# A change to a kernel

A Trainium2 kernel in Tile. Each change is traced through the code before it is run; then its result is given, and at the end why.

## The inputs

From the reference program:

~~~python
kernel_name = 'mk_vit_tower_d2_tok_img256_9cb0e7'
~~~

The reference program's inputs, by name, type and shape:

~~~text
x: float32 [4, 3, 224, 224]
L0_tok_ln1_g: float32 [192]
L0_tok_ln1_b: float32 [192]
L0_tok_W1: float32 [192, 256]
L0_tok_b1: float32 [256]
L0_tok_ln2_g: float32 [256]
L0_tok_ln2_b: float32 [256]
L0_tok_Wp1: float32 [256, 256]
L0_tok_bp1: float32 [256]
L0_tok_lnp_g: float32 [256]
L0_tok_lnp_b: float32 [256]
L0_tok_Wp2: float32 [256, 256]
L0_tok_bp2: float32 [256]
L0_attn_gamma: float32 [256]
L0_attn_beta: float32 [256]
L0_attn_Wq: float32 [256, 256]
L0_attn_Wk: float32 [256, 256]
L0_attn_Wv: float32 [256, 256]
L0_attn_Wg: float32 [256, 256]
L0_attn_bg: float32 [256]
L0_attn_Wo: float32 [256, 256]
L0_attn_bo: float32 [256]
L0_ffn_router_w1: float32 [256, 128]
L0_ffn_router_b1: float32 [128]
L0_ffn_router_w2: float32 [128, 6]
L0_ffn_router_b2: float32 [6]
L0_ffn_expert_w1: float32 [6, 256, 256]
L0_ffn_expert_b1: float32 [6, 256]
L0_ffn_expert_w2: float32 [6, 256, 256]
L0_ffn_expert_b2: float32 [6, 256]
L0_ffn_expert_w3: float32 [6, 256, 256]
L0_ffn_expert_b3: float32 [6, 256]
L1_attn_W_qkv: float32 [256, 768]
L1_attn_b_qkv: float32 [768]
L1_attn_W_out: float32 [256, 256]
L1_attn_b_out: float32 [256]
L1_ffn_sW1: float32 [256, 256]
L1_ffn_sb1: float32 [256]
L1_ffn_sW2: float32 [256, 128]
L1_ffn_sb2: float32 [128]
L1_ffn_sW3: float32 [128, 256]
L1_ffn_sb3: float32 [256]
L1_ffn_eW1: float32 [4, 256, 128]
L1_ffn_eb1: float32 [4, 128]
L1_ffn_eW2: float32 [4, 128, 64]
L1_ffn_eb2: float32 [4, 64]
L1_ffn_eW3: float32 [4, 64, 256]
L1_ffn_eb3: float32 [4, 256]
L1_ffn_gW: float32 [256, 4]
L1_ffn_gb: float32 [4]
~~~

## The kernel

This version passes the check below. Parts that the changes do not touch are left out, as marked.

~~~python
import math
from contextlib import ExitStack
import concourse.bass as bass
import concourse.tile as tile
from concourse import mybir
from concourse.masks import make_identity
from concourse._compat import with_exitstack
F32 = mybir.dt.float32
I32 = mybir.dt.int32
AF = mybir.ActivationFunctionType
ALU = mybir.AluOpType
AX = mybir.AxisListType
P = 128
TT = 112
NI = 4
TPI = 7
NT = NI * TPI
SEQ = TPI * TT
TOK = NI * SEQ
REP = 3
D = 256
# ... lines 22 to 26 left out
GT = 4
GN = GT * TT
HALF = SEQ // 2
E0 = 6
E1 = 4
BLK = 256
NBLK = (2 * TOK - E0) // BLK + E0
NEARLY = -(-(2 * 2 * SEQ - E0 * (BLK - 1)) // BLK)
QMAX = -(-TOK // BLK)
CAP = QMAX * BLK
DUMMY = E0 * CAP
XROWS = DUMMY + BLK
EW = 6 * D + 4
# ... lines 40 to 42 left out
def tile_vit_tower(ctx: ExitStack, tc: tile.TileContext, a: dict, out: bass.AP):
    nc = tc.nc
    const = ctx.enter_context(tc.tile_pool(name="const", bufs=1))
    res = ctx.enter_context(tc.tile_pool(name="res", bufs=1))
    small = ctx.enter_context(tc.tile_pool(name="small", bufs=3))
    layer0 = ctx.enter_context(ExitStack())
    wts = layer0.enter_context(tc.tile_pool(name="wts", bufs=1))
    psum = ctx.enter_context(tc.tile_pool(name="psum", bufs=7, space=bass.MemoryType.PSUM))
    psum_s = ctx.enter_context(tc.tile_pool(name="psum_s", bufs=1, space=bass.MemoryType.PSUM))
# ... lines 52 to 80 left out
    for n in (E0, E1):
# ... lines 82 to 86 left out
    before = const.tile([TT, TT], F32, tag="before", name="before")
# ... lines 88 to 91 left out
    base0 = const.tile([TT, E0], F32, tag="base0", name="base0")
    for e in range(E0):
        nc.vector.memset(base0[:, e : e + 1], float(CAP * e))
    NQ = QMAX * E0
    table = const.tile([1, 4, NQ], F32, tag="table", name="table")
    for q in range(QMAX):
        nc.vector.memset(table[:, 0, q * E0 : (q + 1) * E0], float(BLK * q))
    by_e = table.rearrange("r k (q e) -> r k q e", e=E0)
    for e in range(E0):
        for k, v in ((1, CAP * e - DUMMY), (2, EW * e), (3, D * e)):
# ... lines 102 to 114 left out
    rows = {}
    plan = []
    def want(key, src, n, width=P):
        rows[key] = sum(k for _, k, _ in plan)
# ... lines 119 to 127 left out
    want("eb1_0", a["L0_ffn_expert_b1"].rearrange("e (r p) -> (e r) p", p=P), 2 * E0)
    want("eb2_0", a["L0_ffn_expert_b2"].rearrange("e (r p) -> (e r) p", p=P), 2 * E0)
    want("eb1_1", a["L1_ffn_eb1"], E1)
    want("eb2_1", a["L1_ffn_eb2"].rearrange("(r i) k -> r (i k)", i=2), E1 // 2)
# ... lines 132 to 138 left out
    cols = const.tile([P, nrows], F32, tag="cols", name="cols")
    def col(key, i=0, n=P):
        return cols[:n, rows[key] + i : rows[key] + i + 1]
    def col2(key):
        return cols[:, rows[key] : rows[key] + 2]
    def spread(pool, key, src, eng=nc.gpsimd):
        n = src.shape[0]
        t = pool.tile([TT, n], F32, tag=key, name=key)
        eng.dma_start(out=t, in_=src.partition_broadcast(TT))
        return t
    def weight(pool, key, src, p=P, eng=nc.sync):
        k, n = src.shape
        t = pool.tile([p, k // p, n], F32, tag=key, name=key)
        eng.dma_start(out=t, in_=src.rearrange("(c p) n -> p c n", p=p))
        return t
    attention = ctx.enter_context(ExitStack())
    attw = attention.enter_context(tc.tile_pool(name="attw", bufs=1, side="right"))
    vT = attw.tile([P, 2, TOK], F32, tag="vT", name="vT")
    norm = [None]
    attr = attention.enter_context(tc.tile_pool(name="attr", bufs=2, side="right"))
    front = ctx.enter_context(ExitStack())
    tokw = front.enter_context(tc.tile_pool(name="tokw", bufs=2, side="right"))
    tok = ctx.enter_context(ExitStack())
    tokp = tok.enter_context(tc.tile_pool(name="tok", bufs=1))
# ... lines 163 to 165 left out
    for b in range(NI):
# ... lines 167 to 172 left out
    nc.scalar.dma_start(out=ln1[:1], in_=a["L0_tok_ln1_g"].unsqueeze(0))
    nc.scalar.dma_start(out=ln1[1:], in_=a["L0_tok_ln1_b"].unsqueeze(0))
# ... lines 175 to 177 left out
    dram = ctx.enter_context(tc.tile_pool(name="dram", bufs=1, space=bass.MemoryType.DRAM))
    xrows = dram.tile([XROWS, D], F32, tag="xrows", name="xrows")
    yrows = dram.tile([XROWS, D], F32, tag="yrows", name="yrows")
    b1 = spread(tokp, "b1", a["L0_tok_b1"])
# ... lines 182 to 189 left out
    Wk = weight(attw, "Wk", a["L0_attn_Wk"])
    Wv = weight(attw, "Wv", a["L0_attn_Wv"])
    bo = spread(attw, "bo", a["L0_attn_bo"])
    Wq = weight(attw, "Wq", a["L0_attn_Wq"])
    Wg = weight(attw, "Wg", a["L0_attn_Wg"])
    Wo = weight(attw, "Wo", a["L0_attn_Wo"])
    rw1 = weight(wts, "rw1", a["L0_ffn_router_w1"])
    rw2 = wts.tile([P, E0], F32, tag="rw2", name="rw2")
    nc.sync.dma_start(out=rw2, in_=a["L0_ffn_router_w2"])
    rb2 = spread(wts, "rb2", a["L0_ffn_router_b2"])
# ... lines 200 to 252 left out
    def mm_rows(tiles, xT, w, name, chunks=2):
        pm = ps_tile(name)[:TT].rearrange("p (t d) -> p t d", t=2)
        for i, t in enumerate(tiles):
# ... lines 256 to 260 left out
    def over(vec, n):
        return vec.unsqueeze(1).to_broadcast([TT, n, vec.shape[1]])
# ... lines 263 to 267 left out
    pT = tokp.tile([P, 2, NI * HP, HP], F32, tag="pT", name="pT")
    def turn_patches(k):
        for c in range(2):
# ... lines 271 to 278 left out
            nc.scalar.copy(
                pT[:, c, :, k * GT : (k + 1) * GT],
                pt[:, :GN].rearrange("p (w q) -> p q w", w=GT),
# ... lines 282 to 320 left out
    def patch_scales(st):
# ... lines 322 to 330 left out
        nc.vector.tensor_tensor(
            rr, v.unsqueeze(1).to_broadcast([TT, 4, HP]),
            mod4.unsqueeze(2).to_broadcast([TT, 4, HP]), ALU.mult,
# ... lines 334 to 344 left out
    with tc.manual_schedule(engines={mybir.EngineType.DVE, mybir.EngineType.PE}):
# ... lines 346 to 366 left out
        nc.vector.tensor_copy(cols, pc[:, :nrows])
    pTf = pT.rearrange("p c q w -> p c (q w)")
    def added(pm_of, dst, bias, stats, scale=None):
# ... lines 370 to 373 left out
        for two in halves(range(GT)):
# ... lines 375 to 379 left out
            else:
                for i, j in enumerate(two):
# ... lines 382 to 401 left out
    def turned_rows(xn, func, g, b):
        xT = tokw.tile([P, 2, GN], F32, tag=f"xT{g}", name=f"xT{g}")
# ... lines 404 to 439 left out
    def top2(lg, n, E, w):
        def b(x):
            return x.unsqueeze(2).to_broadcast([TT, n, E])
# ... lines 443 to 446 left out
        rk = rank[E][:TT].unsqueeze(1).to_broadcast([TT, n, E])
# ... lines 448 to 478 left out
    def centred_weights():
# ... lines 480 to 483 left out
        nc.vector.tensor_tensor(
            qkw, qkw, mean.unsqueeze(3).to_broadcast([P, 2, 2, D]), ALU.subtract
# ... lines 486 to 490 left out
        nc.vector.tensor_tensor(
            qkb, qkb, meanb.unsqueeze(2).to_broadcast([TT, 2, D]), ALU.subtract
# ... lines 493 to 524 left out
    keys = layer0.enter_context(tc.tile_pool(name="keys", bufs=1, reuse_waits="tile"))
# ... lines 526 to 528 left out
    att = ctx.enter_context(ExitStack())
    attm = att.enter_context(tc.tile_pool(name="attm", bufs=2, reuse_waits="tile"))
# ... lines 531 to 535 left out
    qTs, gates, atts, oTs, sums, rows0, turned0, logits0, picked, mixed = ({} for _ in range(10))
    pqs, pgs = {}, {}
    scatters = []
    def q_mm(s, o):
        if s >= NI:
# ... lines 541 to 548 left out
    def q_copy(s, o):
        if s >= NI:
# ... lines 551 to 553 left out
        for i, pq in enumerate(pqs.pop((s, o))):
            nc.scalar.copy(qTs[s][:, o, i * HALF : (i + 1) * HALF], pq)
    def gate_mm(s, o):
        pgs[s, o] = [
            mm_t(
                HALF, Wg, slice(o * P, (o + 1) * P),
                lambda c: mT[:, c, s * SEQ + i * HALF :][:, :HALF], "pg",
            )
            for i in range(2)
        ]
    def gate_act(s, o):
        gate = gates[s, o] = attr.tile([P, SEQ], F32, tag="gate", name="gate")
        for i, pg in enumerate(pgs.pop((s, o))):
            nc.scalar.activation(
                gate[:, i * HALF : (i + 1) * HALF], pg, AF.Tanh, bias=bgh[:, o : o + 1], scale=0.5
            )
    def products(s, o, ts=range(NI)):
        if s >= NI:
            return
        if s not in atts:
            atts[s] = small.tile([P, 2, NI], F32, tag="part", name="part")
# ... lines 575 to 580 left out
    def weights_of_images(s):
        pl = psum_s.tile([P, 512], F32, tag="pss", name="pl")
        nc.tensor.matmul(
            pl[:, : 2 * NI], headmask, atts[s].rearrange("p o t -> p (o t)"),
            start=True, stop=True,
        )
        plv = pl[:, : 2 * NI].rearrange("p (o t) -> p o t", t=NI)
        w = atts[s] = small.tile([P, 2, NI], F32, tag="att", name="att")
        mx = small.tile([P, 2], F32, tag="mx0", name="mx0")
        nc.vector.tensor_reduce(mx, plv, AX.X, ALU.max)
        nc.vector.tensor_tensor(w, plv, mx.unsqueeze(2).to_broadcast([P, 2, NI]), ALU.subtract)
        nc.scalar.activation(w, w, AF.Exp, scale=scale)
        nc.vector.tensor_reduce(mx, w, AX.X, ALU.add)
        nc.vector.reciprocal(mx, mx)
        nc.vector.scalar_tensor_tensor(
            w, w, 0.5, mx.unsqueeze(2).to_broadcast([P, 2, NI]), ALU.mult, ALU.mult
        )
# ... lines 598 to 605 left out
    def values(s, o, n0, n, ts=range(1, NI)):
        acc = oTs[s][:, o, n0 : n0 + n]
        for t in ts:
            nc.vector.scalar_tensor_tensor(
                acc, vT[:, o, t * SEQ + n0 : t * SEQ + n0 + n], atts[s][:, o, t : t + 1], acc,
                ALU.mult, ALU.add,
            )
        if NI - 1 in ts:
            nc.vector.scalar_tensor_tensor(
                acc, gates[s, o][:, n0 : n0 + n], 1.0, acc, ALU.add, ALU.mult
            )
    def attended(s, two):
        if s not in sums:
            sums[s] = [
                small.tile([TT, TPI], F32, tag=tag, name=tag) for tag in ("nm7", "ss7", "r7")
            ]
        nm, ss, r = sums[s]
        pm = mm_rows(two, lambda c, j: oTs[s][:, c, cut(j, 1)], Wo, "pwo")
        for i, j in enumerate(two):
            ht = h[:, s * TPI + j, :]
            nc.vector.scalar_tensor_tensor(
                ht, pm[:, i, :], 1.0, ht, ALU.mult, ALU.add, accum_out=nm[:, j : j + 1]
            )
        part = nm[:, two[0] : two[-1] + 1]
        nc.vector.tensor_scalar(part, part, -1.0 / D, None, ALU.mult)
        for j in two:
            nc.scalar.activation(
                junk, h[:, s * TPI + j, :], AF.Square, bias=nm[:, j : j + 1],
                accum_out=ss[:, j : j + 1],
            )
    def scales_of(u):
        b, j0, n = u
        nm, ss, r = (x[:, j0 : j0 + n] for x in sums[b])
        nc.scalar.activation(r, ss, AF.Sqrt, scale=1.0 / D, bias=eps[:TT])
    def shifts_of(u):
        b, j0, n = u
        nm, ss, r = (x[:, j0 : j0 + n] for x in sums[b])
        nc.vector.reciprocal(r, r)
        nc.vector.tensor_tensor(nm, nm, r, ALU.mult)
    def rows_of_part(u, both=False):
# ... lines 646 to 652 stand in the diff
            if both and j % 2:
                nc.vector.tensor_scalar(dst, src, v, m, ALU.mult, ALU.add)
            else:
                nc.scalar.activation(dst, src, AF.Identity, scale=v, bias=m)
    def pieces(u):
        b, j0, n = u
        return [(k, min(GT, n - k)) for k in range(0, n, GT)]
    def turn_part(u, both=False):
        b, j0, n = u
        def put(c, pt):
            dst = xT[:, c, cut(k, m)]
            if both and c:
                nc.vector.tensor_copy(dst, pt)
            else:
                nc.scalar.copy(dst, pt)
        xT = turned0[u] = route.tile([P, 2, SEQ], F32, tag="xT0", name="xT0")
        for k, m in pieces(u):
            transposed(rows0[b][:, j0 + k : j0 + k + m], m, put)
    def router(u):
        xT = turned0[u]
        rT = turned0[u] = route.tile([P, SEQ], F32, tag="rT0", name="rT0")
        for k, m in pieces(u):
            nc.scalar.activation(
                rT[:, cut(k, m)],
                mm_t(m * TT, rw1, slice(0, P), lambda c: xT[:, c, cut(k, m)], "pr"),
                AF.Relu, bias=col("router_b1"),
            )
    def router_logits(u):
        b, j0, n = u
        rT = turned0.pop(u)
        pr = psum_s.tile([P, 512], F32, tag="pss", name="plg")
        for j in range(n):
            nc.tensor.matmul(
                pr[:TT, j * E0 : (j + 1) * E0], rT[:, cut(j, 1)], rw2, start=True, stop=True
            )
        logits0[u] = pr[:TT, : n * E0].rearrange("p (j e) -> p j e", e=E0)
    running = [None]
    def choose(u):
        b, j0, n = u
        def t7(tag, *shape):
            return small.tile([TT, *shape], F32, tag=tag, name=tag)
        def wide(x):
            return x.unsqueeze(2).to_broadcast([TT, n, E0])
        rk = rank[E0][:TT].unsqueeze(1).to_broadcast([TT, n, E0])
        lg = t7("lg7", n, E0)
        nc.vector.tensor_tensor(lg, logits0.pop(u), over(rb2, n), ALU.add)
        m = t7("m7", n)
        nc.vector.tensor_reduce(m, lg, AX.X, ALU.max)
        nc.vector.tensor_tensor(lg, lg, wide(m), ALU.subtract)
        sel = t7("sel7", 2, n, E0)
        nc.vector.scalar_tensor_tensor(sel[:, 0], lg, 0.0, rk, ALU.is_equal, ALU.mult)
        nc.vector.tensor_reduce(m, sel[:, 0], AX.X, ALU.max)
        nc.vector.tensor_tensor(sel[:, 0], sel[:, 0], wide(m), ALU.is_equal)
        left = t7("left7", n, E0)
        nc.vector.scalar_tensor_tensor(left, sel[:, 0], -1e30, lg, ALU.mult, ALU.add)
        second = t7("second7", n)
        nc.vector.tensor_reduce(second, left, AX.X, ALU.max)
        nc.vector.tensor_tensor(sel[:, 1], left, wide(second), ALU.is_equal)
        nc.vector.tensor_tensor(sel[:, 1], sel[:, 1], rk, ALU.mult)
        nc.vector.tensor_reduce(m, sel[:, 1], AX.X, ALU.max)
        nc.vector.tensor_tensor(sel[:, 1], sel[:, 1], wide(m), ALU.is_equal)
        tiles = t7("tiles7", n + 1, E0)
        if running[0] is None:
            nc.vector.memset(tiles[:, 0, :], 0.0)
        else:
            nc.vector.tensor_copy(tiles[:, 0, :], running[0])
        nc.vector.tensor_tensor(tiles[:, 1:, :], sel[:, 0], sel[:, 1], ALU.add)
        if n == 7:
            odd = tiles.rearrange("p (k i) e -> p k i e", i=2)
            nc.vector.tensor_tensor(odd[:, :, 1], odd[:, :, 1], odd[:, :, 0], ALU.add)
            for k in (0, 4):
                nc.vector.tensor_tensor(
                    tiles[:, k + 2 : k + 4], tiles[:, k + 2 : k + 4], over(tiles[:, k + 1], 2),
                    ALU.add,
                )
            nc.vector.tensor_tensor(tiles[:, 4:], tiles[:, 4:], over(tiles[:, 3], 4), ALU.add)
        else:
            for j in range(n):
                nc.vector.tensor_tensor(tiles[:, j + 1], tiles[:, j + 1], tiles[:, j], ALU.add)
        running[0] = tiles[:, n, :]
        picked[u] = sel, tiles
        mixed[u] = lg, second
    def count(u):
        b, j0, n = u
        sel, tiles = picked[u]
        pc = psum_s.tile([P, 512], F32, tag="pss", name="pcount")
        out_ = pc[:TT, : n * E0]
        for k in range(2):
            nc.tensor.matmul(
                out_, before, sel[:, k].rearrange("p j e -> p (j e)"), start=(k == 0), stop=False
            )
        nc.tensor.matmul(
            out_, allones, tiles[:, :n, :].rearrange("p j e -> p (j e)"), start=False, stop=True
        )
        picked[u] = sel, out_.rearrange("p (j e) -> p j e", e=E0)
    def send(u):
        b, j0, n = u
        t0 = b * TPI + j0
        sel, before_ = picked.pop(u)
        at = small.tile([TT, n, E0], F32, tag="at7", name="at7")
        nc.vector.tensor_tensor(at, before_, over(base0, n), ALU.add)
        nc.vector.tensor_tensor(
            sel, sel, at.unsqueeze(1).to_broadcast([TT, 2, n, E0]), ALU.mult
        )
        place = small.tile([TT, 2, n], F32, tag="place7", name="place7")
        nc.vector.tensor_reduce(place, sel, AX.X, ALU.add)
        nc.vector.tensor_copy(pos[:, :, t0 : t0 + n], place)
        for j in range(n):
            for k in range(2):
                put = nc.gpsimd.indirect_dma_start(
                    out=xrows[:, :],
                    out_offset=bass.IndirectOffsetOnAxis(
                        ap=pos[:, k, t0 + j : t0 + j + 1], axis=0
                    ),
                    in_=rows0[b][:, j0 + j, :], in_offset=None,
                )
                tc.declare_no_dep(put.ins, group="scatter", reason="distinct rows")
                tc.add_to_no_dep_group("scatter", put.ins)
                if b >= 2:
                    tc.declare_no_dep(put.ins, group="early block", reason="distinct rows")
                    tc.add_to_no_dep_group("late scatter", put.ins)
                scatters.append(put.ins.name)
    def rows_in_all():
        often = small.tile([TT, QMAX, E0], F32, tag="often", name="often", bufs=1)
        nc.vector.tensor_copy(often, running[0].unsqueeze(1).to_broadcast([TT, QMAX, E0]))
        pn = psum_s.tile([P, 512], F32, tag="pss", name="ptotal")[:NQ, :1]
# ... lines 779 to 783 left out
        pp = psum_s.tile([P, 512], F32, tag="pss", name="pplace")[:NQ, :1]
# ... lines 785 to 791 left out
        pm = psum_s.tile([P, 512], F32, tag="pss", name="pmeta")
# ... lines 793 to 812 left out
    def later_blocks():
        pn = rows_in_all()
        used = small.tile([NQ, 1], F32, tag="used", name="used", bufs=1)
        nc.vector.tensor_tensor(used, pn, tcol[:, 0:1], ALU.is_gt)
        nc.vector.tensor_tensor(used, used, taken, ALU.subtract)
        metas[1] = meta_of(used, numbered(used), NBLK - NEARLY)
# ... lines 819 to 822 left out
    def mix2(u):
        b, j0, n = u
        lg, second = mixed[u]
        z = small.tile([TT, n], F32, tag="z7", name="z7")
        nc.vector.tensor_reduce(z, lg, AX.X, ALU.add)
        nc.vector.reciprocal(z, z)
        nc.vector.scalar_tensor_tensor(second, second, 1.0, z, ALU.subtract, ALU.mult)
        nc.scalar.activation(second, second, AF.Exp)
    def mix3(u):
        b, j0, n = u
        t0 = b * TPI + j0
        lg, second = mixed.pop(u)
        first = wk[:, 0, t0 : t0 + n]
        z = small.tile([TT, n], F32, tag="z7", name="z7")
        nc.vector.tensor_scalar(z, second, 1.0, None, ALU.add)
        nc.vector.reciprocal(first, z)
        nc.vector.tensor_tensor(wk[:, 1, t0 : t0 + n], second, first, ALU.mult)
# ... lines 840 to 852 left out
    def keys_values(g):
        t0 = groups[g][0]
        at = cut(t0, GT)
# ... lines 856 to 862 left out
        for w, dst in ((Wk, kT), (Wv, vT)):
            for o in range(2):
                nc.scalar.copy(
                    dst[:, o, at],
                    mm_t(GN, w, slice(o * P, (o + 1) * P), lambda c: mT[:, c, at], "pkv"),
                )
            if dst is kT and g + 1 < len(groups):
                second_rows(g + 1, stats)
        ht = h[:, t0 : t0 + GT, :]
        nc.vector.tensor_tensor(ht, ht, over(bo, GT), ALU.add)
    with tc.manual_schedule(engines=by_hand):
        second_rows(0, second_norm(0))
        tokenize(len(groups))
        keys_values(0)
        tokenize(len(groups) + 1)
        for g in range(1, len(groups)):
            keys_values(g)
            if g == 1:
                for o in range(2):
                    q_mm(0, o)
                    q_copy(0, o)
            t, rest = divmod((g + 1) * GT, TPI)
            if rest < GT and g + 1 < len(groups):
                for o in range(2):
                    products(0, o, [t - 1])
    front.close()
    route = attention.enter_context(
        tc.tile_pool(name="route", bufs=1, side="right", reuse_waits="tile")
    )
    junk = route.tile([TT, D], F32, tag="junk", name="junk")
    with tc.manual_schedule(engines=by_hand):
        for s in range(NI - 1):
            u = (s - 1, 0, TPI) if s else None
            past = (s - 2, 0, TPI) if s >= 2 else None
# ... lines 897 to 902 stand in the diff
                    products(0, o, [NI - 1])
            else:
                products(s, 1, range(2))
            if u:
# ... lines 907 to 923 stand in the diff
            if past:
                mix2(past)
            if u:
                choose(u)
                count(u)
            q_mm(s + 1, 1)
            q_copy(s + 1, 1)
            values(s, 1, 0, SEQ, range(1, 3))
            if u:
                send(u)
            if past:
                mix3(past)
            values(s, 1, 0, SEQ, range(3, NI))
            products(s + 1, 0, range(2))
            for k, two in enumerate(halves(range(TPI))):
                attended(s, two)
                if k < 2:
                    products(s + 1, 0, [2 + k])
            if s == 2:
                early_blocks()
    ewf, work, scattered = [None], [None], len(scatters)
    own, rowof, inT, hid2, h1s = ({} for _ in range(5))
    def meta(k, i):
        return metas[0][0:1, k, i : i + 1] if i < NEARLY else (
            metas[1][0:1, k, i - NEARLY : i - NEARLY + 1]
        )
    def load(i):
        if i >= NBLK:
            return
        row = rowof[i] = nc.sync.value_load(meta(0, i), min_val=0, max_val=DUMMY)
        x = inT[i] = work[0].tile([P, 2, D], F32, tag="xb", name="xb", bufs=4)
        get = nc.sync.dma_start(
            out=x, in_=xrows[bass.ds(row, BLK), :].rearrange("(t p) d -> p t d", p=P)
        )
        if i < NEARLY:
            tc.declare_no_dep(get.ins, group="late scatter", reason="distinct rows")
            tc.add_to_no_dep_group("early block", get.ins)
        for name in scatters[: scattered if i < NEARLY else None]:
            tc.add_manual_dep(
                get.ins, name,
                mybir.DependencyInfo(
                    mybir.DependencyClass.Sync, mybir.DependencyReason.DATA
                ),
                reason="rows scattered",
            )
    def own_weights(i):
# ... lines 970 to 976 stand in the diff
            return
        x = inT.pop(i)
        pt = ps_tile("ptb").rearrange("p (c n) -> p c n", c=2)
        for c in range(2):
            for t in range(2):
                nc.tensor.transpose(
                    pt[:, c, t * P : (t + 1) * P], x[:, t, c * P : (c + 1) * P], ident
                )
        xT = inT[i] = work[0].tile([P, 2, BLK], F32, tag="xTb", name="xTb")
        nc.scalar.copy(xT, pt)
    def hidden(i, k):
        w = own[i]
        src = inT.pop(i) if k == 0 else h1s.pop(i)
        wm = w[:, k * 2 * D : (k + 1) * 2 * D].rearrange("p (c n) -> p c n", c=2)
        dst = work[0].tile([P, 2, BLK], F32, tag=f"hb{k}", name=f"hb{k}")
        for o in range(2):
            pm = ps_tile("pb")[:, :BLK]
            for c in range(2):
                nc.tensor.matmul(
                    pm, wm[:, c, o * P : (o + 1) * P], src[:, c, :],
                    start=(c == 0), stop=(c == 1),
                )
            b = w[:, 6 * D + 2 * k + o : 6 * D + 2 * k + o + 1]
            if o == 0 or i < NEARLY:
                nc.scalar.activation(dst[:, o, :], pm, AF.Relu, bias=b)
            else:
                nc.vector.tensor_scalar(dst[:, o, :], pm, b, 0.0, ALU.add, ALU.max)
        (hid2 if k else h1s)[i] = dst
    def rows_back(i):
        src, w = hid2.pop(i), own.pop(i)
        wm = w[:, 4 * D : 6 * D].rearrange("p (c n) -> p c n", c=2)
        pm = ps_tile("pyb").rearrange("p (t d) -> p t d", t=2)
        for t in range(2):
            for c in range(2):
                nc.tensor.matmul(
                    pm[:, t, :], src[:, c, t * P : (t + 1) * P], wm[:, c, :],
                    start=(c == 0), stop=(c == 1),
                )
        off = nc.vector.value_load(meta(2, i), min_val=0, max_val=(E0 - 1) * D)
        y = work[0].tile([P, 2, D], F32, tag="yb", name="yb")
        nc.vector.tensor_tensor(
            y, pm, eb3[:, bass.ds(off, D)].unsqueeze(1).to_broadcast([P, 2, D]), ALU.add
        )
        put = nc.sync.dma_start(
            out=yrows[bass.ds(rowof.pop(i), BLK), :].rearrange("(t p) d -> p t d", p=P), in_=y
        )
        tc.declare_no_dep(put.ins, group="fetched", reason="other rows")
    s = NI - 1
    past, u, ua, ub = (s - 2, 0, TPI), (s - 1, 0, TPI), (s, 0, GT), (s, GT, TPI - GT)
    rest = (GN, SEQ - GN)
    with tc.manual_schedule(engines=by_hand):
        scales_of(u)
        gate_mm(s, 0)
        gate_mm(s, 1)
# ... lines 1031 to 1145 stand in the diff
            mix3(v)
    assert NEARLY == 7
    attention.close()
    w1p = ctx.enter_context(tc.tile_pool(name="w1p", bufs=1, side="right", reuse_waits="tile"))
    Wqkv = weight(w1p, "Wqkv", a["L1_attn_W_qkv"])
# ... lines 1151 to 1177 stand in the diff
    lina = linear.enter_context(
        tc.tile_pool(name="lina", bufs=2, side="right", reuse_waits="tile")
    )
    xas = [lina.tile([TT, GT, XW], F32, tag=f"xa{i}", name=f"xa{i}", bufs=1) for i in range(4)]
    for xa in xas:
        nc.gpsimd.memset(xa[:, :, D : D + 2], 1.0)
    xTs, qTs, uks, qks, sums, gs, kvos, stats, ys = ({} for _ in range(9))
    def fetch(u):
        if u >= len(units):
            return
        b, j0, n = units[u]
        y = ys[u] = lina.tile([TT, GT, 2, D], F32, tag="ys", name="ys", bufs=3)
        for j in range(n):
            for k in range(2):
                t = b * TPI + j0 + j
                got = nc.gpsimd.indirect_dma_start(
                    out=y[:, j, k, :], out_offset=None, in_=yrows[:, :],
                    in_offset=bass.IndirectOffsetOnAxis(ap=pos[:, k, t : t + 1], axis=0),
                )
                tc.add_to_no_dep_group("fetched", got.ins)
    def stats_one(u, j):
        if u >= len(units) or j >= units[u][2]:
            return
        b, j0, n = units[u]
        t = b * TPI + j0 + j
        for k in range(2):
            nc.vector.scalar_tensor_tensor(
                h[:, t, :], ys[u][:, j, k, :], wk[:, k, t : t + 1], h[:, t, :],
                ALU.mult, ALU.add,
            )
        if j == 0:
# ... lines 1209 to 1212 left out
        nc.vector.bn_stats(st[:, j, :], h[:, b * TPI + j0 + j, :])
        nc.vector.bn_aggr(mv[:, j, :], st[:, j, :])
    def normalise(u):
# ... lines 1216 to 1218 left out
        t0 = b * TPI + j0
# ... lines 1220 to 1232 left out
    def x_t(u):
        n = units[u][2]
        xT = xTs[u] = lina.tile([P, 2, GN], F32, tag="lxT", name="lxT", bufs=4)
        transposed(xas[u % 4], n, lambda c, pt: copy_out(xT[:, c, : n * TT], pt))
    after = {}
    for u, (b, j0, n) in enumerate(units[:3]):
        last = (b * TPI + j0 + n) * TT
        most = {2: 8, 4: 18}.get(-(-last // BLK), NBLK)
        after[u] = min(NBLK, NEARLY + most) - 1
    assert after[0] < after[1] < after[2] == NBLK - 1
    with tc.manual_schedule(engines={mybir.EngineType.DVE, mybir.EngineType.SP}):
        own_weights(NEARLY)
        turned(NEARLY)
        for i in range(NEARLY, NBLK + 1):
            if i < NBLK:
                load(i + 3)
                hidden(i, 0)
            rows_back(i - 1)
            own_weights(i + 1)
            turned(i + 1)
            if i < NBLK:
                hidden(i, 1)
            if i == NEARLY + 1:
                centred_weights()
            if i == NEARLY + 3:
                Wvo, bvo, bres = layer1_weights()
            for u in range(3):
                if i - 1 == after[u]:
                    fetch(u)
            for u, wait in ((0, 4), (1, 2)):
                j = i - 1 - after[u] - wait
                if 0 <= j < units[u][2]:
                    stats_one(u, j)
                elif j == units[u][2]:
                    normalise(u)
# ... lines 1268 to 1273 stand in the diff
    for w in ws:
        nc.vector.memset(w, 0.0)
        nc.vector.memset(w[:, :, E1 : E1 + 1], 1.0)
    xns, xT1s, wTs, wbs = {}, {}, {}, {}
    def rows_in(g):
        if g < len(groups):
            xns[g] = normalised(lambda j: h[:, g * GT + j, :], GT)
    def turn_rows(g):
        if g < len(groups):
            xT = xT1s[g] = early.tile([P, 2, GN], F32, tag="xT1", name="xT1")
            transposed(xns.pop(g), GT, lambda c, pt: copy_out(xT[:, c, :], pt))
    def gate(g):
        if g >= len(groups):
            return
        xT = xT1s[g]
        pg = psum_s.tile([P, 512], F32, tag="pss", name="pgate")[:, :TT]
        for c in range(2):
            for j in range(GT):
                nc.tensor.matmul(
                    pg[32 * j : 32 * (j + 1), :], gW[:, c, :], xT[:, c, cut(j, 1)],
                    start=(c == 0), stop=(c == 1),
                )
        gT = early.tile([P, TT], F32, tag="gT", name="gT", bufs=1)
        nc.scalar.copy(gT, pg)
        pt = psum_s.tile([P, 512], F32, tag="pss", name="pgT1")[:TT, :P]
        nc.tensor.transpose(pt, gT, ident)
        lg = small.tile([TT, GT, E1], F32, tag="lg1", name="lg1")
        nc.vector.tensor_tensor(
            lg, pt.rearrange("p (j e) -> p j e", e=32)[:, :, :E1], over(gb, GT), ALU.add
        )
        top2(lg, GT, E1, ws[g % 2][:, :, :E1])
    def weights_out(g):
        if g >= len(groups):
            return
        pt = psum_s.tile([P, 512], F32, tag="pss", name="pws")[:, :TT]
# ... lines 1309 to 1313 left out
        wb = wbs[g] = late[0].tile([P, E1 // 2, GN], F32, tag="wb", name="wb")
        by_e = wd.rearrange("(j q) t -> q j t", q=32)
        for r in range(E1 // 2):
# ... lines 1317 to 1321 left out
    def shared1(g):
        s1 = early.tile([P, 2, GN], F32, tag="hid0", name="s1")
        for o in range(2):
            pm = mm_t(GN, sW1, slice(o * P, (o + 1) * P), lambda c: xT1s[g][:, c, :], "ps1")
# ... lines 1326 to 1328 left out
    lin = linear.enter_context(tc.tile_pool(name="lin", bufs=2, reuse_waits="tile"))
# ... lines 1330 to 1382 left out
    def q_t(u):
        n = units[u][2]
        qT = qTs[u] = lin.tile([P, 2, GN], F32, tag="lqT", name="lqT", bufs=3)
        transposed(qks.pop(u), n, lambda c, pt: copy_out(qT[:, c, : n * TT], pt))
    def k_x(b):
        acc = sums.pop(b)
        pn = psum_s.tile([P, 512], F32, tag="pss", name="pn")
# ... lines 1390 to 1399 left out
        for c in range(2):
            pg = ps_tile("pukx")[:, : D + 2]
            for j in range(TPI):
                u, k = (2 * b, j) if j < GT else (2 * b + 1, j - GT)
                nc.tensor.matmul(
                    pg, uks[u][:, k, c * P : (c + 1) * P], xas[u % 4][:, k, : D + 2],
                    start=(j == 0), stop=(j == TPI - 1),
# ... lines 1407 to 1434 left out
    def rows_out(u):
        b, j0, n = units[u]
        xT, qT, kvo = xTs.pop(u), qTs.pop(u), kvos[b]
        for two in halves(range(n)):
            pm = ps_tile("pout")[:TT].rearrange("p (t d) -> p t d", t=2)
            for i, j in enumerate(two):
# ... lines 1441 to 1450 left out
            t = b * TPI + j0 + two[0]
# ... lines 1452 to 1454 left out
    for u in range(len(units) + 3):
# ... lines 1456 to 1483 left out
        if u >= 2 and u % 2 == 0 and u // 2 <= NI:
            k_x(u // 2 - 1)
    linear.close()
    with tc.tile_pool(name="ffn1", bufs=2) as work:
        late[0] = work
        s1 = shared1(0)
        weights_out(0)
        for g, tiles in enumerate(groups):
# ... lines 1492 to 1497 left out
            def first(e1, r):
                for i in range(2):
                    pm = mm_t(GN, eW1[2 * r + i], slice(0, P), lambda c: xT[:, c, :], "pe1")
                    bias_relu(e1[:, i, :], pm, col("eb1_1", 2 * r + i))
            def second(e1, r):
                p2 = ps_tile("pe2")
                for i in range(2):
                    nc.tensor.matmul(
                        p2[64 * i : 64 * (i + 1), :GN], eW2[:, 2 * r + i, :], e1[:, i, :],
                        start=True, stop=True,
                    )
                e2 = work.tile([P, GN], F32, tag=f"e2_{r}", name="e2")
                nc.scalar.activation(e2, p2[:, :GN], AF.Relu, bias=col("eb2_1", r))
                nc.vector.tensor_tensor(e2, wbs[g][:, r, :], e2, ALU.mult)
                return e2
            e1 = [work.tile([P, 2, GN], F32, tag=f"hid1_{r}", name="e1", bufs=1) for r in range(2)]
            first(e1[0], 0)
            gate(g + 1)
            s2 = work.tile([P, GN], F32, tag="rT", name="s2")
            bias_relu(s2, mm_t(GN, sW2, slice(0, P), lambda c: s1[:, c, :], "ps2"), col("sb2"))
# ... lines 1518 to 1521 left out
            for j in range(GT):
                k = slice(32 * j, 32 * j + E1 + 1)
                nc.tensor.matmul(pms[j], wT[k], lastb[k], start=True, stop=False)
            for j in range(GT):
                nc.tensor.matmul(pms[j], s2[:, cut(j, 1)], sW3[:, 0, :], start=False, stop=False)
            pairs.append(second(e1[1], 1))
            steps = [(r, j) for r in range(E1 // 2) for j in range(GT)]
            if g == len(groups) - 1:
                steps.sort(key=lambda x: x[1])
            for r, j in steps:
                nc.tensor.matmul(
                    pms[j], pairs[r][:, cut(j, 1)], eW3[:, r, :], start=False, stop=(r == 1)
                )
            weights_out(g + 1)
            for j, t in enumerate(tiles):
                nc.vector.tensor_tensor(h[:, t, :], pms[j], h[:, t, :], ALU.add)
                b, i = divmod(t, TPI)
# ... lines 1539 to 1541 left out
_INS = [
# ... lines 1543 to 1548 left out
    "L1_attn_W_qkv", "L1_attn_b_qkv", "L1_attn_W_out", "L1_attn_b_out", "L1_ffn_sW1", "L1_ffn_sb1",
    "L1_ffn_sW2", "L1_ffn_sb2", "L1_ffn_sW3", "L1_ffn_sb3", "L1_ffn_eW1", "L1_ffn_eb1",
    "L1_ffn_eW2", "L1_ffn_eb2", "L1_ffn_eW3", "L1_ffn_eb3", "L1_ffn_gW", "L1_ffn_gb",
]
def kernel(**inputs):
# ... lines 1554 to 1564 left out
    out = nc.dram_tensor("out_0_dram", (NI, REP * SEQ, D), F32, kind="ExternalOutput").ap()
# ... lines 1566 to 1569 left out
~~~

## The check

Each version is built for the chip and then run in the instruction-level simulator with its race detector on. The run must end, and the outputs must be finite and agree with the reference within bounds. A version can fail by a data race, a semaphore race, a deadlock, NaN or inf, wrong values, a read of memory that it has not written, or a refusal by the build. The simulator fills memory that was never written with NaN and refuses most reads of bytes that still belong to an earlier tile. Tile gives a tile its slot at its first write; tiles of one tag take their slots in the order in which the code first writes them, while other ready work may be reordered; a deadlock over slots is found when the kernel is built. The race detector takes semaphore waits and drains, with what follows from them, as order. Queue order serves between TensorE's matmuls and transposes, except in the row-tile case below; on another engine it does not order a compute instruction's write after an earlier compute instruction's read, whatever the distance. It also counts as data races, when nothing orders them, two engines on one PSUM bank and 32-partition quadrant, reads included; two matmuls from different row tiles of one tiling mode into one bank and quadrant; and two Pool instructions in which different Q7 cores both read or both write the same 16 partitions, the cores being counted from each operand's start partition. A wait on an engine's compute instruction covers its earlier compute instructions. Most reads of SBUF or PSUM bytes last written under another tensor's name are refused, padding included.

## Change 1, to the kernel above

~~~diff
--- before.py
+++ after.py
@@ -646,7 +646,7 @@
         b, j0, n = u
         nm, ss, r = sums[b]
         if j0 == 0:
-            rows0[b] = route.tile([TT, TPI, D], F32, tag="xn0", name="xn0", bufs=3)
+            rows0[b] = route.tile([TT, TPI, D], F32, tag="xn0", name="xn0", bufs=2)
         for j in range(j0, j0 + n):
             dst, src = rows0[b][:, j, :], h[:, b * TPI + j, :]
             m, v = nm[:, j : j + 1], r[:, j : j + 1]
@@ -897,6 +897,7 @@
             if u:
                 scales_of(u)
             gate_mm(s, 0)
+            gate_mm(s, 1)
             gate_act(s, 0)
             if s == 0:
                 for o in range(2):
@@ -907,17 +908,17 @@
                 shifts_of(u)
                 rows_of_part(u)
                 products(s, 1, range(2, NI))
+            weights_of_images(s)
+            if u:
                 turn_part(u)
-            weights_of_images(s)
             first_value(s, 0, 0, SEQ, nc.vector)
             first_value(s, 1, 0, SEQ, nc.scalar)
+            gate_act(s, 1)
             if past:
                 mix1(past)
             if u:
                 router(u)
                 router_logits(u)
-            gate_mm(s, 1)
-            gate_act(s, 1)
             values(s, 0, 0, SEQ)
             q_mm(s + 1, 0)
             q_copy(s + 1, 0)
@@ -970,7 +971,7 @@
         if i >= NBLK:
             return
         off = nc.vector.value_load(meta(1, i), min_val=0, max_val=(E0 - 1) * EW)
-        w = own[i] = work[0].tile([P, EW], F32, tag="own", name="own")
+        w = own[i] = work[0].tile([P, EW], F32, tag="own", name="own", bufs=3)
         nc.vector.tensor_copy(w, ewf[0][:, bass.ds(off, EW)])
     def turned(i):
         if i >= NBLK:
@@ -1031,115 +1032,114 @@
         gate_act(s, 0)
         products(s, 1, range(2))
         shifts_of(u)
-        rows_of_part(u)
+        gate_act(s, 1)
         products(s, 1, range(2, NI))
-        turn_part(u)
-        gate_act(s, 1)
+        weights_of_images(s)
     att.close()
     work[0] = layer0.enter_context(tc.tile_pool(name="blocks", bufs=2, reuse_waits="tile"))
     ew = keys.tile([P, E0, EW], F32, tag="kq", name="ew")
     ewf[0] = ew.rearrange("p e n -> p (e n)")
-    for e in range(E0):
-        for i, name in enumerate(("expert_w1", "expert_w2", "expert_w3")):
-            nc.sync.dma_start(
-                out=ew[:, e, i * 2 * D : (i + 1) * 2 * D].rearrange("p (c n) -> p c n", c=2),
-                in_=a[f"L0_ffn_{name}"][e].rearrange("(c p) n -> p c n", p=P),
-            )
     eb3 = work[0].tile([P, E0 * D], F32, tag="eb3", name="eb3", bufs=1)
     nc.gpsimd.dma_start(
         out=eb3, in_=a["L0_ffn_expert_b3"].rearrange("e n -> (e n)").partition_broadcast(P)
     )
     with tc.manual_schedule(engines=by_hand | {ENG.SP}):
-        for i in range(4):
+        for i in range(3):
             load(i)
-        weights_of_images(s)
+        for e in range(E0):
+            for i, name in enumerate(("expert_w1", "expert_w2", "expert_w3")):
+                nc.sync.dma_start(
+                    out=ew[:, e, i * 2 * D : (i + 1) * 2 * D].rearrange("p (c n) -> p c n", c=2),
+                    in_=a[f"L0_ffn_{name}"][e].rearrange("(c p) n -> p c n", p=P),
+                )
+        load(3)
         first_value(s, 0, 0, GN, nc.vector)
         first_value(s, 1, 0, GN, nc.scalar)
+        rows_of_part(u)
         mix1(past)
-        router(u)
-        router_logits(u)
         values(s, 0, 0, GN)
-        mix2(past)
-        choose(u)
-        count(u)
-        values(s, 1, 0, GN, range(1, 3))
-        send(u)
-        mix3(past)
+        values(s, 1, 0, GN)
+        turn_part(u)
         for o in range(2):
             first_value(s, o, *rest, nc.scalar)
-        values(s, 1, 0, GN, range(3, NI))
-        for i in (0, 1):
-            b = cols[:, rows[f"eb{i + 1}_0"] :][:, : 2 * E0].rearrange("p (e r) -> p e r", r=2)
-            nc.vector.tensor_copy(ew[:, :, 6 * D + 2 * i : 6 * D + 2 * i + 2], b)
-        turned(0)
         values(s, 0, *rest, range(1, 3))
         attended(s, [0, 1])
         values(s, 0, *rest, range(3, NI))
         attended(s, [2, 3])
+        values(s, 1, *rest)
+        router(u)
+        scales_of(ua)
+        router_logits(u)
+        attended(s, [4, 5])
+        shifts_of(ua)
+        rows_of_part(ua)
+        attended(s, [6])
+        for i in (0, 1):
+            b = cols[:, rows[f"eb{i + 1}_0"] :][:, : 2 * E0].rearrange("p (e r) -> p e r", r=2)
+            nc.vector.tensor_copy(ew[:, :, 6 * D + 2 * i : 6 * D + 2 * i + 2], b)
+        choose(u)
+        turned(0)
+        turn_part(ua)
         own_weights(0)
-        scales_of(ua)
+        mix2(past)
+        scales_of(ub)
+        count(u)
         hidden(0, 0)
-        values(s, 1, *rest, range(1, 3))
+        shifts_of(ub)
+        rows_of_part(ub, both=True)
         own_weights(1)
         turned(1)
+        router(ua)
+        send(u)
         hidden(0, 1)
-        shifts_of(ua)
-        rows_of_part(ua)
-        values(s, 1, *rest, range(3, NI))
+        turn_part(ub, both=True)
+        router_logits(ua)
+        own_weights(2)
         hidden(1, 0)
         rows_back(0)
         load(4)
-        turn_part(ua)
-        attended(s, [4, 5])
-        attended(s, [6])
-        router(ua)
-        scales_of(ub)
-        own_weights(2)
+        choose(ua)
+        mix3(past)
+        router(ub)
         turned(2)
         hidden(1, 1)
-        shifts_of(ub)
-        rows_of_part(ub, both=True)
-        router_logits(ua)
-        turn_part(ub, both=True)
-        choose(ua)
+        count(ua)
         hidden(2, 0)
+        send(ua)
         rows_back(1)
         load(5)
-        count(ua)
-        router(ub)
+        router_logits(ub)
         own_weights(3)
         turned(3)
         hidden(2, 1)
-        send(ua)
-        router_logits(ub)
+        choose(ub)
         hidden(3, 0)
         rows_back(2)
         load(6)
-        choose(ub)
         own_weights(4)
+        count(ub)
         turned(4)
         hidden(3, 1)
-        count(ub)
+        send(ub)
         hidden(4, 0)
         rows_back(3)
-        send(ub)
         own_weights(5)
         turned(5)
+        later_blocks()
         hidden(4, 1)
-        later_blocks()
         hidden(5, 0)
         rows_back(4)
+        load(7)
+        load(8)
         own_weights(6)
         turned(6)
-        load(7)
-        load(8)
         hidden(5, 1)
         hidden(6, 0)
         rows_back(5)
         load(9)
-        hidden(6, 1)
         for v in (u, ua, ub):
             mix1(v)
+        hidden(6, 1)
         for v in (u, ua, ub):
             mix2(v)
         for v in (u, ua, ub):
@@ -1151,27 +1151,6 @@
     Wout = weight(w1p, "Wout", a["L1_attn_W_out"])
     bqkv = spread(w1p, "bqkv", a["L1_attn_b_qkv"], nc.sync)
     bout = spread(w1p, "bout", a["L1_attn_b_out"], nc.sync)
-    fw1 = ctx.enter_context(
-        tc.tile_pool(name="ffn1w", bufs=1, side="right", reuse_waits="tile")
-    )
-    sW1 = weight(fw1, "sW1", a["L1_ffn_sW1"])
-    sW2 = weight(fw1, "sW2", a["L1_ffn_sW2"])
-    sW3 = weight(fw1, "sW3", a["L1_ffn_sW3"])
-    eW1 = [weight(fw1, f"eW1_{e}", a["L1_ffn_eW1"][e]) for e in range(E1)]
-    eW2 = fw1.tile([P, E1, 64], F32, tag="eW2", name="eW2")
-    nc.sync.dma_start(out=eW2, in_=a["L1_ffn_eW2"].rearrange("e k n -> k e n"))
-    eW3 = fw1.tile([P, E1 // 2, D], F32, tag="eW3", name="eW3")
-    nc.sync.dma_start(out=eW3, in_=a["L1_ffn_eW3"].rearrange("(r i) k n -> (i k) r n", i=2))
-    gW = fw1.tile([P, 2, 32], F32, tag="gW", name="gW")
-    nc.vector.memset(gW, 0.0)
-    nc.sync.dma_start(out=gW[:, :, :E1], in_=a["L1_ffn_gW"].rearrange("(c p) n -> p c n", p=P))
-    gb = spread(fw1, "gb", a["L1_ffn_gb"])
-    lastb = fw1.tile([P, D], F32, tag="lastb", name="lastb")
-    for j in range(GT):
-        nc.gpsimd.dma_start(out=lastb[32 * j : 32 * j + E1], in_=a["L1_ffn_eb3"])
-        nc.gpsimd.dma_start(
-            out=lastb[32 * j + E1 : 32 * j + E1 + 1], in_=a["L1_ffn_sb3"].unsqueeze(0)
-        )
     units = [(b, j0, n) for b in range(NI) for j0, n in ((0, 4), (4, 3))]
     XW = D + 8
     linear = ctx.enter_context(ExitStack())
@@ -1268,6 +1247,25 @@
             if i - 1 == after[0] + 10:
                 x_t(0)
     layer0.close()
+    fw1 = ctx.enter_context(tc.tile_pool(name="ffn1w", bufs=1, reuse_waits="tile"))
+    sW1 = weight(fw1, "sW1", a["L1_ffn_sW1"])
+    sW2 = weight(fw1, "sW2", a["L1_ffn_sW2"])
+    sW3 = weight(fw1, "sW3", a["L1_ffn_sW3"])
+    eW1 = [weight(fw1, f"eW1_{e}", a["L1_ffn_eW1"][e]) for e in range(E1)]
+    eW2 = fw1.tile([P, E1, 64], F32, tag="eW2", name="eW2")
+    nc.sync.dma_start(out=eW2, in_=a["L1_ffn_eW2"].rearrange("e k n -> k e n"))
+    eW3 = fw1.tile([P, E1 // 2, D], F32, tag="eW3", name="eW3")
+    nc.sync.dma_start(out=eW3, in_=a["L1_ffn_eW3"].rearrange("(r i) k n -> (i k) r n", i=2))
+    gW = fw1.tile([P, 2, 32], F32, tag="gW", name="gW")
+    nc.vector.memset(gW, 0.0)
+    nc.sync.dma_start(out=gW[:, :, :E1], in_=a["L1_ffn_gW"].rearrange("(c p) n -> p c n", p=P))
+    gb = spread(fw1, "gb", a["L1_ffn_gb"], nc.sync)
+    lastb = fw1.tile([P, D], F32, tag="lastb", name="lastb")
+    for j in range(GT):
+        nc.sync.dma_start(out=lastb[32 * j : 32 * j + E1], in_=a["L1_ffn_eb3"])
+        nc.sync.dma_start(
+            out=lastb[32 * j + E1 : 32 * j + E1 + 1], in_=a["L1_ffn_sb3"].unsqueeze(0)
+        )
     early = ctx.enter_context(tc.tile_pool(name="ffn1a", bufs=2, reuse_waits="tile"))
     norm[0] = early
     ws = [early.tile([TT, GT, 32], F32, tag=f"ws{i}", name=f"ws{i}", bufs=1) for i in range(2)]
~~~

### Trace

1. Hunks in order.
 - `xn0` in `route`: bufs 3 to 2.
 - Loop over `s`: `gate_mm(s, 1)` moves up beside `gate_mm(s, 0)`. `weights_of_images(s)` comes before `turn_part(u)`. `gate_act(s, 1)` follows the two `first_value` calls. This touches the 7 PSUM slots of `psum`, the one slot `pss`, and tag `gate`.
 - `own`: bufs 2 to 3 in `blocks`.
 - Tail: `weights_of_images(s)` before `att.close()`, the `ew` DMAs inside the SP schedule between `load(2)` and `load(3)`, and a new order of router, block and attention calls. Tags touched: `xT0`, `rT0`, `pss`, `lg7`, `second7`, `sel7`, `tiles7`, `xb`, `xTb`, `own`.
 - `fw1` moves from the right side before the loop over the later blocks to the left side after `layer0.close()`. `gb` and `lastb` now load through `nc.sync`.

2. `xn0` with two slots. The writes are `rows0[0]` at s=1, `rows0[1]` at s=2, `rows0[2]` in the tail, then `rows0[3]` at `rows_of_part(ua)`. Could `rows0[3]` need image 2's slot before `send(u)`? It is the fourth tile. Image 2 took image 0's slot, which was read last by `send` at s=1. Image 3 takes image 1's, read last by `send` at s=2. Both readers are coded earlier, and the release covers the scatter DMAs, because the group declarations name DMA against DMA only. `rows_of_part(ub)` does not allocate, since `j0 == 0` is false. No cycle.

3. PSUM in the loop. `gate_mm(s,0)` and `gate_mm(s,1)` hold 4 banks, and `gate_act(s,0)` frees 2. `turn_part(u)` has pieces (0,4) and (4,3), two chunks each, so four tiles at most if each chunk takes one. 2+4=6 of 7. Taken in rotation, the eighth tile lands on the first `pg`, which is already read. The ACT copies of `turn_part` precede `gate_act(s,1)` in ACT's order and do not need it. `ps_tile` itself is left out. The tail already held four gate banks.

4. `gate` has 2 slots. `gate_act(s,1)` takes the slot of `gates[s-1,1]`, read last by `values(s-1,1,0,SEQ,range(3,NI))` in the previous trip. It is still written before `values(s,1,...)` reads it. For s=3, `gate_act(s,1)` precedes both `values(s,1,...)` calls.

5. `pss`, one slot. In the loop: `pl` is read by DVE inside `weights_of_images`, `plg` by `choose`, and `pcount` by `send`. In the tail the order is `pl`; `router_logits(u)`, `choose(u)`; `count(u)`, `send(u)`; `router_logits(ua)`, `choose(ua)`; `count(ua)`, `send(ua)`; `router_logits(ub)`, `choose(ub)`; `count(ub)`, `send(ub)`; `later_blocks`. Is any writer coded before the previous reader? `send(u)` stands after `router(ua)` and before `router_logits(ua)`, so the closest pair holds. Each reader comes before the next first write.

6. `xT0` and `rT0`, one slot each (`route`, bufs=1). `turn_part(u)`, `router(u)`, `turn_part(ua)`, `router(ua)`, `turn_part(ub)`, `router(ub)`: each `xT0` is read before the next. For `rT0`, `router_logits(u)` precedes `router(ua)`, and `router_logits(ua)` precedes `router(ub)`. Closed.

7. `lg7` and `second7`, three slots, live until `mix3`. `mix3(past)` now stands after `choose(ua)`. Live at `choose(ua)` are image 1, image 2 and ua, which is three; image 0 was ended by `mix3` at s=2. `choose(ub)` needs image 1's slot, and `mix3(past)` is coded before it. Then u, ua and ub stay live to the end, again three. One more choose before `mix3(past)` would have deadlocked; this order does not. `mix1` is left out, but `mix1(past)`, `mix2(past)`, `mix3(past)` keep their order.

8. `sel7` and `tiles7`: `picked[u]` is sent before `choose(ua)`. `running[0]` is the preceding `tiles`, one back of three slots.

9. Attention data. `attended(s,[0,1])` and `[2,3]` follow both `values(s,0,0,GN)` and `values(s,1,0,GN)`, the latter with default `ts` 1..3, which includes the gate product. `attended [4,5]` and `[6]` follow `values(s,0,*rest,range(3,NI))` and `values(s,1,*rest)`, with `first_value(s,o,*rest)` earlier. `scales_of(ua)` needs sums 0..3, present. `scales_of(ub)` follows `attended(s,[6])`. `shifts_of(ua)` rewrites nm only in columns 0..3, after their Square reads.

10. `own`. `own_weights(2)` now precedes `rows_back(0)`, so 0, 1 and 2 are live, and three slots suffice. `own_weights(3)` follows `rows_back(1)`, `own_weights(4)` follows `rows_back(2)`, and `own_weights(6)` follows `rows_back(4)`. The later loop has `rows_back(i-1)` before `own_weights(i+1)`. `xTb` has 2: `turned(2)` follows `hidden(0,0)`, and `turned(3)` follows `hidden(1,0)`. Both hold.

11. SP order. `load(0..2)` wait on image 0 and 1 scatters, on `metas[0]`, and on space freed by `attm`. The `ew` DMAs wait on the old `kq` tile's readers, apparently the products issued earlier. Neither group needs the other's data. `xb` has 4: `load(4)` needs `turned(0)`, `load(7)` needs `turned(3)`, `load(8)` needs `turned(4)`; all stand before. `load(7)` also waits on every scatter and on `metas[1]`. `send(ub)` and `later_blocks()` precede it, and neither needs SP's later put of `rows_back(5)`. No cycle.

12. `ew` bias columns: the DVE copies stand before `own_weights(0)`, and `choose(u)` between them is harmless. The 18 DMAs cover columns 0..6D, while 6D..6D+4 come from the two copies of two columns. All of `own` is written when copied.

13. Early reads of `xrows`: `scattered` is still taken after images 0 and 1. Moving `send(ua)` against `load(5)` concerns rows declared disjoint, because early blocks are full blocks of the first two images. `load(7)` onward wait for every name in `scatters`, and all sends are coded before it.

14. `fw1`. Does anything printed use `gW`, `sW1`, `eW*`, `gb` or `lastb` before `layer0.close()`? The users are `gate`, `shared1` and the ffn loop, all later. `layer1_weights` is left out, though it is called before the move; its result names suggest `Wqkv`, `Wout`, `bout`. Left stack order is fw1, early, lin, ffn1, and `lin` closes before ffn1 opens. Right keeps w1p and lina. `lastb` rows 32j..32j+4 are written by two DMAs, and `lastb[k]` reads exactly those five. `gW` is memset, then loaded. The sync DMAs are fp32 to fp32, with no cast. The Trainium skill's DMA page limits HWDGE on casts and accumulates, neither of which is present.

15. Space. In the block phase `own` adds 1540·4=6160 B on the left, while `xn0` gives up 7·256·4=7168 B on the right while `route` is open. After `attention.close()` fw1 is absent from the right, and its weights exceed 6160 B. In the linear phase the sum is unchanged apart from freed layer0 space.

16. Weighing. No printed line gives a fault. The riskiest new access is `choose(ua)` taking a fourth `lg7`/`second7` tile before `mix3(past)`; it is closed by the `mix3(past)` of trip s=2, which ended image 0's pair. Next is `own_weights(2)` before `rows_back(0)`, closed by `bufs=3`. A small risk rests on the hidden `layer1_weights`, `mix1` and `ps_tile`. The forecast is that it passes.

Verdict before the run: it passes the check (chance of passing: 83 in 100).

### Result

The version passed the check. It also gave the right result on a Trainium2 chip.

## Why change 1 passed

A near version deadlocked:

~~~text
DeadlockException: Deadlock detected!
Tile plg_2900 (needed by I-2901, InstMatmult from kernel.py::685) is waiting for a slot of tag 'pss' of pool 'psum_s' (bufs=1); all of that tag's slots are held by pcount_2896.
If the tiles on a line above must be live at the same time, raise bufs= for their tag or give some of them another tag.
  line 1564, in kernel: with tile.TileContext(nc) as tc:
~~~

From that version to this one:

~~~diff
--- before.py
+++ after.py
@@ -1082,4 +1082,5 @@
         turn_part(ua)
         own_weights(0)
+        mix2(past)
         scales_of(ub)
         count(u)
@@ -1098,16 +1099,16 @@
         rows_back(0)
         load(4)
-        mix2(past)
         choose(ua)
+        mix3(past)
         router(ub)
         turned(2)
         hidden(1, 1)
         count(ua)
-        router_logits(ub)
         hidden(2, 0)
+        send(ua)
         rows_back(1)
         load(5)
+        router_logits(ub)
         own_weights(3)
-        send(ua)
         turned(3)
         hidden(2, 1)
@@ -1124,5 +1125,4 @@
         rows_back(3)
         own_weights(5)
-        mix3(past)
         turned(5)
         later_blocks()
~~~

The case turns on tag `pss`: `psum_s` has `bufs=1`, so `router_logits`, `count` and `later_blocks` share one bank. The code and the message decide this: a new `pss` tile needs the last reader of the old one to be reachable.

In this version `send(ua)` stands before `router_logits(ub)`. `send` reads the count through `nc.vector.tensor_tensor(at, before_, over(base0, n), ALU.add)`, which frees the slot. The pairs of u and ub have the same order: `send(u)` before `router_logits(ua)`, and `send(ub)` before `later_blocks()`.

The near version had `count(ua)`, `router_logits(ub)`, `hidden(2, 0)`, `rows_back(1)`, and only then `send(ua)`. Its message says that `plg_2900` waits for `pss`, held by `pcount_2896`. These are very likely the tiles of ub and ua, though the message names no unit.

The likely cycle follows from the hand-set order. TensorE stops at the `plg` matmul, so the matmuls of `rows_back(1)` behind it do not run. VectorE waits for them at `rows_back(1)`, and `send(ua)` stands behind that.

The near version yields no program. This version also gave the right result on the chip.

The trace in hindsight. Step 5 decided it: it lists the `pss` tiles in code order and finds each reader before the next first write, including `count(ua), send(ua)` before `router_logits(ub)`. It called the u pair the closest and did not single out the ua pair, where the near version failed.

Step 7 overstates one point: it keeps `lg7` live until `mix3`, but the printed lines of `mix3` only pop `lg`, and its last printed read is in `mix2`; only `second7` is read in `mix3`. No other false step was found. The counts hold: three `second7` tiles live at `choose(ua)`, three `own` tiles before `rows_back(0)`, 6160 B and 7168 B.

Step 11 guessed at the readers of the old `kq` tile. Step 13 rested on the left-out `early_blocks`, and step 14 on `layer1_weights`. Steps 3 and 7 left `ps_tile` and `mix1` open. The pass settles these for this build. The near version also had step 7's order, with `choose(ub)` before `mix3(past)`, so four `second7` tiles would be live on three slots; the message names only `pss`, so that second hang was not shown by itself, and the repair removes both.

To carry over. When calls are reordered under a manual schedule, list every tile of each one-slot tag in code order and check that the last reader of each comes before the next first write. Check too that no instruction ahead of that reader on its engine waits for work queued behind that write.
